# A change to a kernel

A Trainium2 kernel in Tile for eight cores. Each change is traced through the code before it is run; then its result is given, and at the end why.

## The reference

~~~python
import numpy as np
import jax
import jax.numpy as jnp
def _softmax(x, axis=-1):
    return jax.nn.softmax(x, axis=axis)
def _gelu(x):
    return jax.nn.gelu(x, approximate=True)
def _silu(x):
    return jax.nn.silu(x)
def _sigmoid(x):
    return jax.nn.sigmoid(x)
def _layernorm(x, axis=-1, eps=1e-05):
    m = jnp.mean(x, axis=axis, keepdims=True)
    v = jnp.var(x, axis=axis, keepdims=True)
    return (x - m) / jnp.sqrt(v + eps)
def _scatter_add(tgt, idx, src, axis=0):
    return tgt.at[idx].add(src)
def _segment_sum(src, seg, n):
    return jax.ops.segment_sum(src, seg, n)
kernel_name = 'mk_sandwich_d1_jaxref_r8_631e5f'
def setup_float32(seed: int=0):
    np.random.seed(seed)
    _w = jnp.asarray
    def _L0_attn_setup():
        import jax, jax.numpy as jnp
        import numpy as np
        B, N, E, HD = (4, 256, 256, 128)
        E2 = 2 * E
        EPS = 1e-06
        key = jax.random.key(0)
        ks = jax.random.split(key, 7)
        s = 0.02
        return {'x': jax.random.normal(ks[0], (B, N, E), dtype=jnp.float32), 'Wq1': jax.random.normal(ks[1], (E, HD), dtype=jnp.float32) * s, 'Wq2': jax.random.normal(ks[2], (HD, E2), dtype=jnp.float32) * s, 'Wk1': jax.random.normal(ks[3], (E, HD), dtype=jnp.float32) * s, 'Wk2': jax.random.normal(ks[4], (HD, E2), dtype=jnp.float32) * s, 'Wv': jax.random.normal(ks[5], (E, E2), dtype=jnp.float32) * s, 'Wo': jax.random.normal(ks[6], (E2, E), dtype=jnp.float32) * s, 'norm_w': jnp.ones((E2,), dtype=jnp.float32)}
    _L0_attn_in = _L0_attn_setup()
    def _L0_ffn_setup():
        import jax, jax.numpy as jnp
        import numpy as np
        N_BLOCKS = 6
        DIM = 256
        HIDDEN = 4 * DIM
        LN_EPS = 1e-05
        W_SCALE = 0.02
        def _block(x, w1, b1, w2, b2):
            h = jax.nn.gelu(jnp.einsum('bsd,hd->bsh', x, w1) + b1, approximate=False)
            return jnp.einsum('bsh,dh->bsd', h, w2) + b2 + x
        def _layernorm(x, g, b):
            mu = jnp.mean(x, axis=-1, keepdims=True)
            var = jnp.mean(jnp.square(x - mu), axis=-1, keepdims=True)
            return (x - mu) * jax.lax.rsqrt(var + LN_EPS) * g + b
        key = jax.random.key(0)
        ks = jax.random.split(key, 4)
        x = jax.random.normal(ks[0], (4, 256, DIM), dtype=jnp.float32)
        W1 = jax.random.normal(ks[1], (N_BLOCKS, HIDDEN, DIM), dtype=jnp.float32) * W_SCALE
        B1 = jnp.zeros((N_BLOCKS, HIDDEN), dtype=jnp.float32)
        W2 = jax.random.normal(ks[2], (N_BLOCKS, DIM, HIDDEN), dtype=jnp.float32) * W_SCALE
        B2 = jnp.zeros((N_BLOCKS, DIM), dtype=jnp.float32)
        LN_G = jnp.ones((N_BLOCKS - 1, DIM), dtype=jnp.float32)
        LN_B = jnp.zeros((N_BLOCKS - 1, DIM), dtype=jnp.float32)
        return {'x': x, 'W1': W1, 'B1': B1, 'W2': W2, 'B2': B2, 'LN_G': LN_G, 'LN_B': LN_B}
    _L0_ffn_in = _L0_ffn_setup()
    _d = {'L0_attn_x': _L0_attn_in['x'], 'L0_attn_Wq1': _L0_attn_in['Wq1'], 'L0_attn_Wq2': _L0_attn_in['Wq2'], 'L0_attn_Wk1': _L0_attn_in['Wk1'], 'L0_attn_Wk2': _L0_attn_in['Wk2'], 'L0_attn_Wv': _L0_attn_in['Wv'], 'L0_attn_Wo': _L0_attn_in['Wo'], 'L0_attn_norm_w': _L0_attn_in['norm_w'], 'L0_ffn_W1': _L0_ffn_in['W1'], 'L0_ffn_B1': _L0_ffn_in['B1'], 'L0_ffn_W2': _L0_ffn_in['W2'], 'L0_ffn_B2': _L0_ffn_in['B2'], 'L0_ffn_LN_G': _L0_ffn_in['LN_G'], 'L0_ffn_LN_B': _L0_ffn_in['LN_B']}
    _x0 = _d['L0_attn_x']
    _d['L0_attn_x'] = jax.random.normal(jax.random.fold_in(jax.random.key(0), 1), (4, 512, 256), dtype=_x0.dtype)
    del _x0
    return _d
def reference_float32(L0_attn_x, L0_attn_Wq1, L0_attn_Wq2, L0_attn_Wk1, L0_attn_Wk2, L0_attn_Wv, L0_attn_Wo, L0_attn_norm_w, L0_ffn_W1, L0_ffn_B1, L0_ffn_W2, L0_ffn_B2, L0_ffn_LN_G, L0_ffn_LN_B):
    def _L0_attn_ref(x, Wq1, Wq2, Wk1, Wk2, Wv, Wo, norm_w):
        import jax, jax.numpy as jnp
        import numpy as np
        B, N, E, HD = (4, 256, 256, 128)
        E2 = 2 * E
        EPS = 1e-06
        q = jax.nn.silu(x @ Wq1 @ Wq2)
        log_f_raw = x @ Wk1 @ Wk2
        v = x @ Wv
        f = jax.nn.sigmoid(log_f_raw)
        log_f = jax.nn.log_sigmoid(f)
        a = jnp.exp(log_f)
        k = 1.0 - a
        def combine(c1, c2):
            a1, b1 = c1
            a2, b2 = c2
            return (a1 * a2, a2 * b1 + b2)
        _, h = jax.lax.associative_scan(combine, (a, k * v), axis=1)
        out = q * h
        out = out * jax.lax.rsqrt(jnp.mean(out * out, axis=-1, keepdims=True) + EPS)
        out = out * norm_w
        return out @ Wo
    def _L0_ffn_ref(x, W1, B1, W2, B2, LN_G, LN_B):
        import jax, jax.numpy as jnp
        import numpy as np
        N_BLOCKS = 6
        DIM = 256
        HIDDEN = 4 * DIM
        LN_EPS = 1e-05
        W_SCALE = 0.02
        def _block(x, w1, b1, w2, b2):
            h = jax.nn.gelu(jnp.einsum('bsd,hd->bsh', x, w1) + b1, approximate=False)
            return jnp.einsum('bsh,dh->bsd', h, w2) + b2 + x
        def _layernorm(x, g, b):
            mu = jnp.mean(x, axis=-1, keepdims=True)
            var = jnp.mean(jnp.square(x - mu), axis=-1, keepdims=True)
            return (x - mu) * jax.lax.rsqrt(var + LN_EPS) * g + b
        for i in range(N_BLOCKS):
            x = _block(x, W1[i], B1[i], W2[i], B2[i])
            if i < N_BLOCKS - 1:
                x = _layernorm(x, LN_G[i], LN_B[i])
        return x
    x = L0_attn_x
    x = x + _layernorm(_L0_attn_ref(_layernorm(x, axis=-1), L0_attn_Wq1, L0_attn_Wq2, L0_attn_Wk1, L0_attn_Wk2, L0_attn_Wv, L0_attn_Wo, L0_attn_norm_w), axis=-1)
    x = x + _layernorm(_L0_ffn_ref(_layernorm(x, axis=-1), L0_ffn_W1, L0_ffn_B1, L0_ffn_W2, L0_ffn_B2, L0_ffn_LN_G, L0_ffn_LN_B), axis=-1)
    return x
_drawn_inputs = setup_float32
def setup_float32(seed=0):
    import zlib
    import numpy as np
    out = dict(_drawn_inputs(seed))
    spreads = {'L0_attn_norm_w': (1.0, 0.2),
     'L0_ffn_B1': (0.0, 0.1),
     'L0_ffn_B2': (0.0, 0.1),
     'L0_ffn_LN_G': (1.0, 0.2),
     'L0_ffn_LN_B': (0.0, 0.1)}
    factors = {'L0_attn_Wk1': 6.352, 'L0_attn_Wk2': 6.374}
    for name, (base, spread) in spreads.items():
        noise = np.random.default_rng([zlib.crc32(name.encode()), seed]).standard_normal(out[name].shape)
        drawn = base * np.exp(spread * noise) if base else spread * noise
        out[name] = jnp.asarray(drawn.astype(out[name].dtype))
    for name, factor in factors.items():
        out[name] = (out[name] * factor).astype(out[name].dtype)
    return out
def setup_inputs():
    return {k: jnp.asarray(v).astype(jnp.bfloat16) for k, v in setup_float32(0).items()}
def reference(**inputs):
    out = reference_float32(**{k: v.astype(jnp.float32) for k, v in inputs.items()})
    return jax.tree.map(lambda v: v.astype(jnp.bfloat16), out)
~~~

## The kernel

This version passes the check below.

~~~python
import numpy as np
import concourse.bass as bass
from concourse import mybir
from concourse.masks import make_identity
AF = mybir.ActivationFunctionType
ALU = mybir.AluOpType
BF = mybir.dt.bfloat16
F32 = mybir.dt.float32
CORES = ("core_a", "core_b", "hbm")
HALO = 96
NT = HALO + 256
D = 256
NB = 6
def input_shard_spec():
    return {
        "L0_attn_x": (("core_a", "core_b"), None, None),
        "L0_ffn_W1": (None, CORES, None),
        "L0_ffn_W2": (None, None, CORES),
    }
def kernel(tc, ins, outs):
    nc = tc.nc
    groups = [list(range(8))]
    x = ins["L0_attn_x"]
    out = outs[0]
    mask_src = nc.inline_tensor(
        np.concatenate([np.zeros((128, 1)), np.ones((128, 1))]).astype(np.float32), name="halo_mask")
    with (
        tc.sbuf_pool(name="const", bufs=1) as cp,
        tc.sbuf_pool(name="work", bufs=2) as wp,
        tc.psum_pool(name="ps", bufs=2) as pp,
    ):
        def ph(dtype=F32, name="h"):
            return pp.tile([128, 2, 512], F32, tag="h", name=name)
        def py(name="y"):
            return pp.tile([128, 512], F32, tag="y", name=name)
        def pt(dtype=F32, name="t"):
            return pp.tile([128, 512 if dtype == F32 else 1024], dtype, tag="t", name=name)
        half = nc.sync.partition_id() % 2
        x_sb = cp.tile([128, 2, D], BF, name="x_sb")
        x_h = cp.tile([128, D], BF, name="x_h")
        mask = cp.tile([128, 1], F32, name="mask")
        nc.sync.dma_start(out=x_sb[:], in_=x[0, bass.ds(half * 256, 256), :].rearrange("(t p) d -> p t d", p=128))
        nc.sync.dma_start(out=x_h[0:HALO, :], in_=x[0, bass.ds(half * (256 - HALO), HALO), :])
        nc.sync.dma_start(out=mask[:], in_=mask_src[bass.ds(half * 128, 128), :])
        w1s = cp.tile([128, NB, D], BF, name="w1s")
        w2s = cp.tile([128, 2, NB, 128], BF, name="w2s")
        nc.scalar.dma_start(out=w1s[:], in_=ins["L0_ffn_W1"].rearrange("n h d -> h n d"))
        for c in range(2):
            nc.scalar.dma_start(out=w2s[:, c], in_=ins["L0_ffn_W2"][:, c * 128:(c + 1) * 128, :].rearrange("n d h -> d n h"))
        wk1 = cp.tile([128, 2, 128], BF, name="wk1")
        wq1 = cp.tile([128, 2, 128], BF, name="wq1")
        wk2 = cp.tile([128, 512], BF, name="wk2")
        wq2 = cp.tile([128, 512], BF, name="wq2")
        wv = cp.tile([128, 2, 512], BF, name="wv")
        wo = cp.tile([128, 4, D], BF, name="wo")
        nc.sync.dma_start(out=wk1[:], in_=ins["L0_attn_Wk1"].rearrange("(c p) m -> p c m", p=128))
        nc.sync.dma_start(out=wk2[:], in_=ins["L0_attn_Wk2"][:, :])
        nc.sync.dma_start(out=wv[:], in_=ins["L0_attn_Wv"].rearrange("(c p) m -> p c m", p=128))
        nc.sync.dma_start(out=wq1[:], in_=ins["L0_attn_Wq1"].rearrange("(c p) m -> p c m", p=128))
        nc.sync.dma_start(out=wq2[:], in_=ins["L0_attn_Wq2"][:, :])
        nc.sync.dma_start(out=wo[:], in_=ins["L0_attn_Wo"].rearrange("(c p) m -> p c m", p=128))
        prm = cp.tile([128, 128], BF, name="prm")
        b2 = cp.tile([1, NB * D], BF, name="b2")
        nc.vector.memset(prm[:], 0.0)
        nc.sync.dma_start(out=prm[0:48, :], in_=ins["L0_ffn_B1"].rearrange("n (r p) -> (n r) p", p=128))
        nc.sync.dma_start(out=prm[48:58, :], in_=ins["L0_ffn_LN_G"].rearrange("n (r p) -> (n r) p", p=128))
        nc.sync.dma_start(out=prm[58:68, :], in_=ins["L0_ffn_LN_B"].rearrange("n (r p) -> (n r) p", p=128))
        nc.sync.dma_start(out=prm[68:72, :], in_=ins["L0_attn_norm_w"].rearrange("(r p) -> r p", p=128))
        nc.sync.dma_start(out=b2[:], in_=ins["L0_ffn_B2"].rearrange("(o n) d -> o (n d)", o=1))
        ident = cp.tile([128, 128], BF, name="ident")
        make_identity(nc, ident[:])
        nhalf = cp.tile([128, 1], F32, name="nhalf")
        nc.gpsimd.memset(nhalf[:], -0.5)
        ones = cp.tile([1, 128], BF, name="ones")
        nc.gpsimd.memset(ones[:], 1.0)
        def rstd_of(var_ap, eps, rows=128):
            r = wp.tile([128, 1], F32, name="rstd", bufs=4)
            ve = wp.tile([128, 1], F32, name="ve", bufs=4)
            nc.vector.tensor_scalar(ve[0:rows], var_ap, eps, None, op0=ALU.add)
            nc.gpsimd.tensor_tensor(r[0:rows], ve[0:rows], nhalf[0:rows], op=ALU.pow)
            return r
        def stats_of(src, rows=128):
            st = wp.tile([128, 6], F32, name="st", bufs=4)
            mv = wp.tile([128, 2], F32, name="mv", bufs=4)
            nc.vector.bn_stats(st[0:rows], src)
            nc.vector.bn_aggr(mv[0:rows], st[0:rows])
            return mv
        xnT = cp.tile([128, 2, NT], BF, name="xnT")
        tiles = [(x_h, HALO, 0), (x_sb[:, 0], 128, HALO), (x_sb[:, 1], 128, HALO + 128)]
        for j, (src, rows, col) in enumerate(tiles):
            src = src[0:rows, :]
            mv = stats_of(src, rows)
            r = rstd_of(mv[0:rows, 1:2], 1e-5, rows)
            if j == 0:
                rm = wp.tile([128, 1], F32, name="rm")
                nc.vector.tensor_tensor(rm[0:rows], r[0:rows], mask[0:rows], op=ALU.mult)
                r = rm
            xn = wp.tile([128, D], BF, name="xn", bufs=3)
            nc.vector.tensor_scalar(xn[0:rows], src, mv[0:rows, 0:1], r[0:rows], op0=ALU.subtract, op1=ALU.mult)
            p = pt(BF, name="xT")
            for c in range(2):
                nc.tensor.transpose(p[:, c * 128:c * 128 + rows], xn[0:rows, c * 128:(c + 1) * 128], ident[0:rows, 0:rows])
            nc.scalar.copy(xnT[:, :, col:col + rows], p[:, 0:256].rearrange("p (c t) -> p c t", c=2)[:, :, 0:rows])
        mineT = cp.tile([128, NB, 512], BF, name="mineT")
        pieces = [(0, 1), (1, 1), (2, 2), (4, 2)]
        every = [cp.tile([128, 8, n * 512], BF, name=f"every{i}") for i, n in pieces]
        def w_of(i):
            for (s, n), e in zip(pieces, every):
                if s <= i < s + n:
                    return e[:, :, (i - s) * 512:(i - s + 1) * 512]
        for i in range(NB):
            p = pt(BF, name="wT")
            for c in range(2):
                nc.tensor.transpose(p[:, c * 128:(c + 1) * 128], w1s[:, i, c * 128:(c + 1) * 128], ident[:])
            for c in range(2):
                nc.tensor.transpose(p[:, 256 + c * 128:256 + (c + 1) * 128], w2s[:, c, i, :], ident[:])
            nc.scalar.copy(mineT[:, i, :], p[:, 0:512])
        with tc.collective(replica_groups=groups, shared_outs=[e[:] for e in every], sems=4) as cc:
            for k, (s, n) in enumerate(pieces):
                cc.remote_dma_broadcast_einops(
                    every[k][:], mineT[:, s:s + n, :].rearrange("p n f -> p (n f)"), remote_sem=cc.sems[k],
                    repeat="R p f -> S p R f")
            for k in range(4):
                cc.wait_inc(cc.sems[k], 16, acquire=[every[k][:]])
        pc = cp.tile([128, 72], F32, name="pc")
        p = pt(BF, name="pT")
        nc.tensor.transpose(p[:, 0:128], prm[:], ident[:])
        nc.vector.tensor_copy(pc[:], p[:, 0:72])
        wos = cp.tile([128, 4, D], BF, name="wos")
        negw = cp.tile([128, 4], F32, name="negw")
        nc.vector.tensor_scalar(negw[:], pc[:, 68:72], -1.0, None, op0=ALU.mult)
        k1T = cp.tile([128, NT], BF, name="k1T")
        q1T = cp.tile([128, 256], BF, name="q1T")
        p = py(name="k1p")
        for c in range(2):
            nc.tensor.matmul(p[:, 0:NT], wk1[:, c], xnT[:, c, :], start=c == 0, stop=c == 1)
        nc.vector.tensor_copy(k1T[:], p[:, 0:NT])
        p = py(name="q1p")
        for c in range(2):
            nc.tensor.matmul(p[:, 0:256], wq1[:, c], xnT[:, c, HALO:NT], start=c == 0, stop=c == 1)
        nc.vector.tensor_copy(q1T[:], p[:, 0:256])
        oT = cp.tile([128, 4, 256], BF, name="oT")
        for c in range(4):
            cs = slice(c * 128, (c + 1) * 128)
            kv_ps = ph(name="kvp")
            nc.tensor.matmul(kv_ps[:, 0, 0:NT], wk2[:, cs], k1T[:], start=True, stop=True)
            for e in range(2):
                nc.tensor.matmul(kv_ps[:, 1, 0:NT], wv[:, e, cs], xnT[:, e, :], start=e == 0, stop=e == 1)
            q_ps = py(name="qp")
            nc.tensor.matmul(q_ps[:, 0:256], wq2[:, cs], q1T[:], start=True, stop=True)
            f = wp.tile([128, NT], F32, name="f")
            a = wp.tile([128, NT], F32, name="a")
            kv = wp.tile([128, NT], F32, name="kv")
            h = wp.tile([128, NT], BF, name="hscan")
            sq = wp.tile([128, 256], F32, name="sq")
            q = wp.tile([128, 256], BF, name="q")
            nc.scalar.activation(f[:], kv_ps[:, 0, 0:NT], AF.Sigmoid)
            nc.scalar.activation(a[:], f[:], AF.Sigmoid)
            nc.scalar.activation(sq[:], q_ps[:, 0:256], AF.Sigmoid)
            nc.vector.scalar_tensor_tensor(kv[:], a[:], 1.0, kv_ps[:, 1, 0:NT], op0=ALU.subtract, op1=ALU.mult)
            nc.vector.tensor_tensor_scan(h[:], a[:], kv[:], 0.0, op0=ALU.mult, op1=ALU.add)
            nc.vector.tensor_tensor(q[:], sq[:], q_ps[:, 0:256], op=ALU.mult)
            nc.vector.tensor_tensor(oT[:, c, :], q[:], h[:, HALO:NT], op=ALU.mult)
        for c in range(4):
            nc.vector.tensor_scalar(wos[:, c], wo[:, c], negw[:, c:c + 1], None, op0=ALU.mult)
        x1 = [None, None]
        xT = [None, None]
        def to_T(xn, gi):
            p = pt(BF, name="xnp")
            for c in range(2):
                nc.tensor.transpose(p[:, c * 128:(c + 1) * 128], xn[:, c * 128:(c + 1) * 128], ident[:])
            t = wp.tile([128, 2, 128], BF, name="xT", bufs=4)
            if gi is None:
                nc.vector.tensor_copy(t[:].rearrange("p c t -> p (c t)"), p[:, 0:256])
            else:
                for c in range(2):
                    g = pc[:, 48 + gi * 2 + c:49 + gi * 2 + c]
                    b = pc[:, 58 + gi * 2 + c:59 + gi * 2 + c]
                    if c == 0:
                        nc.vector.tensor_scalar(t[:, c], p[:, 0:128], g, b, op0=ALU.mult, op1=ALU.add)
                    else:
                        nc.scalar.activation(t[:, c], p[:, 128:256], AF.Identity, scale=g, bias=b)
            return t
        def attn_out(j):
            js = slice(j * 128, (j + 1) * 128)
            p = py(name="att")
            for c in range(4):
                nc.tensor.matmul(p[:, 0:256], oT[:, c, js], wos[:, c], start=c == 0, stop=c == 3)
            g = pt(name="gram")
            for c in range(4):
                nc.tensor.matmul(g[:, 0:128], oT[:, c, js], oT[:, c, js], start=c == 0, stop=c == 3)
            junk = wp.tile([128, 128], F32, name="junk")
            ms = wp.tile([128, 1], F32, name="ms")
            nc.vector.tensor_tensor_reduce(junk[:], g[:, 0:128], ident[:], op0=ALU.mult, op1=ALU.add,
                                           scale=1.0, scalar=0.0, accum_out=ms[:])
            mv = stats_of(p[:, 0:256])
            v2 = wp.tile([128, 1], F32, name="v2")
            nc.vector.scalar_tensor_tensor(v2[:], ms[:], 1e-5 / 512, mv[:, 1:2], op0=ALU.mult, op1=ALU.add)
            r = rstd_of(v2[:], 1e-11)
            z = wp.tile([128, D], F32, name="z")
            nc.vector.tensor_scalar(z[:], p[:, 0:256], mv[:, 0:1], r[:], op0=ALU.subtract, op1=ALU.mult)
            xo = cp.tile([128, D], F32, name=f"x1_{j}")
            nc.vector.tensor_tensor(xo[:], z[:], x_sb[:, j], op=ALU.add)
            x1[j] = xo
            mv = stats_of(xo[:])
            r = rstd_of(mv[:, 1:2], 1e-5)
            xn = wp.tile([128, D], BF, name="xnf", bufs=3)
            nc.vector.tensor_scalar(xn[:], xo[:], mv[:, 0:1], r[:], op0=ALU.subtract, op1=ALU.mult)
            xT[j] = to_T(xn, None)
        def ffn(i, j):
            w = w_of(i)
            hp = ph(name="hp")
            hv = hp[:].rearrange("p b (c t) -> p (b c) t", c=4)
            t = xT[j]
            hT = wp.tile([128, 8, 128], BF, name="hT")
            for r in range(8):
                for c in range(2):
                    nc.tensor.matmul(hv[:, r], w[:, r, c * 128:(c + 1) * 128], t[:, c], start=c == 0, stop=c == 1)
            for r in range(8):
                nc.scalar.activation(hT[:, r], hv[:, r], AF.Gelu, bias=pc[:, i * 8 + r:i * 8 + r + 1])
            y = py(name="yf")
            nc.tensor.matmul(y[:, 0:256], ones[:], b2[:, i * D:(i + 1) * D], start=True, stop=False)
            for c in range(2):
                nc.tensor.matmul(y[:, c * 128:(c + 1) * 128], t[:, c], ident[:], start=False, stop=False)
            for r in range(8):
                nc.tensor.matmul(y[:, 0:256], hT[:, r], w[:, r, 256:512], start=False, stop=r == 7)
            return y
        def ln(i, j, y):
            mv = stats_of(y[:, 0:256])
            r = rstd_of(mv[:, 1:2], 1e-5)
            xn = wp.tile([128, D], BF, name="xnf", bufs=3)
            nc.vector.tensor_scalar(xn[:], y[:, 0:256], mv[:, 0:1], r[:], op0=ALU.subtract, op1=ALU.mult)
            xT[j] = to_T(xn, i)
        o_mine = cp.tile([128, 2, D], BF, name="o_mine")
        o_all = [cp.tile([128, 8, D], BF, name=f"o_all{j}") for j in range(2)]
        def final(j, y):
            mv = stats_of(y[:, 0:256])
            r = rstd_of(mv[:, 1:2], 1e-5)
            z = wp.tile([128, D], F32, name="z")
            nc.vector.tensor_scalar(z[:], y[:, 0:256], mv[:, 0:1], r[:], op0=ALU.subtract, op1=ALU.mult)
            nc.vector.tensor_tensor(o_mine[:, j], z[:], x1[j][:], op=ALU.add)
        for j in range(2):
            attn_out(j)
        for i in range(NB):
            for j in range(2):
                y = ffn(i, j)
                if i < NB - 1:
                    ln(i, j, y)
                else:
                    final(j, y)
        with tc.collective(replica_groups=groups, shared_outs=[o[:] for o in o_all], sems=2) as cc:
            for j in range(2):
                cc.remote_dma_broadcast_einops(o_all[j][:], o_mine[:, j], remote_sem=cc.sems[j], repeat="R p f -> S p R f")
            for j in range(2):
                cc.wait_inc(cc.sems[j], 16, acquire=[o_all[j][:]])
        ov = out.rearrange("b (h t p) d -> t p (b h) d", t=2, p=128)
        for j in range(2):
            nc.sync.dma_start(out=ov[j], in_=o_all[j][:])
~~~

## The check

Each version is built for the chip and then run in the instruction-level simulator with its race detector on. The run must end, and the outputs must be finite and agree with the reference within bounds. A version can fail by a data race, a semaphore race, a deadlock, NaN or inf, wrong values, a read of memory that it has not written, or a refusal by the build. The simulator fills memory that was never written with NaN and refuses most reads of bytes that still belong to an earlier tile. Tile gives a tile its slot at its first write; tiles of one tag take their slots in the order in which the code first writes them, while other ready work may be reordered; a deadlock over slots is found when the kernel is built.

## Change 1, to the kernel above

~~~diff
--- before.py
+++ after.py
@@ -16,7 +16,9 @@
         "L0_attn_x": (("core_a", "core_b"), None, None),
         "L0_ffn_W1": (None, CORES, None),
         "L0_ffn_W2": (None, None, CORES),
+        "L0_ffn_B1": (None, CORES),
     }
+PW = 514
 def kernel(tc, ins, outs):
     nc = tc.nc
     groups = [list(range(8))]
@@ -29,7 +31,7 @@
         tc.sbuf_pool(name="work", bufs=2) as wp,
         tc.psum_pool(name="ps", bufs=2) as pp,
     ):
-        def ph(dtype=F32, name="h"):
+        def ph(name="h"):
             return pp.tile([128, 2, 512], F32, tag="h", name=name)
         def py(name="y"):
             return pp.tile([128, 512], F32, tag="y", name=name)
@@ -39,96 +41,90 @@
         x_sb = cp.tile([128, 2, D], BF, name="x_sb")
         x_h = cp.tile([128, D], BF, name="x_h")
         mask = cp.tile([128, 1], F32, name="mask")
-        nc.sync.dma_start(out=x_sb[:], in_=x[0, bass.ds(half * 256, 256), :].rearrange("(t p) d -> p t d", p=128))
-        nc.sync.dma_start(out=x_h[0:HALO, :], in_=x[0, bass.ds(half * (256 - HALO), HALO), :])
-        nc.sync.dma_start(out=mask[:], in_=mask_src[bass.ds(half * 128, 128), :])
         w1s = cp.tile([128, NB, D], BF, name="w1s")
         w2s = cp.tile([128, 2, NB, 128], BF, name="w2s")
-        nc.scalar.dma_start(out=w1s[:], in_=ins["L0_ffn_W1"].rearrange("n h d -> h n d"))
-        for c in range(2):
-            nc.scalar.dma_start(out=w2s[:, c], in_=ins["L0_ffn_W2"][:, c * 128:(c + 1) * 128, :].rearrange("n d h -> d n h"))
         wk1 = cp.tile([128, 2, 128], BF, name="wk1")
         wq1 = cp.tile([128, 2, 128], BF, name="wq1")
         wk2 = cp.tile([128, 512], BF, name="wk2")
         wq2 = cp.tile([128, 512], BF, name="wq2")
         wv = cp.tile([128, 2, 512], BF, name="wv")
         wo = cp.tile([128, 4, D], BF, name="wo")
-        nc.sync.dma_start(out=wk1[:], in_=ins["L0_attn_Wk1"].rearrange("(c p) m -> p c m", p=128))
-        nc.sync.dma_start(out=wk2[:], in_=ins["L0_attn_Wk2"][:, :])
+        prm = cp.tile([32, 128], BF, name="prm")
+        bbc = cp.tile([128, 5 * D], BF, name="bbc")
+        brow = cp.tile([128, NB * D], BF, name="brow")
+        nc.vector.memset(prm[:], 0.0)
+        nc.vector.memset(brow[:].bitcast(F32), 0.0)
+        nc.sync.dma_start(out=x_sb[:], in_=x[0, bass.ds(half * 256, 256), :].rearrange("(t p) d -> p t d", p=128))
+        nc.sync.dma_start(out=x_h[0:HALO, :], in_=x[0, bass.ds(half * (256 - HALO), HALO), :])
+        nc.sync.dma_start(out=mask[:], in_=mask_src[bass.ds(half * 128, 128), :])
+        nc.scalar.dma_start(out=wk1[:], in_=ins["L0_attn_Wk1"].rearrange("(c p) m -> p c m", p=128))
+        nc.scalar.dma_start(out=wk2[:], in_=ins["L0_attn_Wk2"][:, :])
+        nc.scalar.dma_start(out=prm[6:16, :], in_=ins["L0_ffn_LN_G"].rearrange("n (r p) -> (n r) p", p=128))
+        nc.scalar.dma_start(out=prm[16:20, :], in_=ins["L0_attn_norm_w"].rearrange("(r p) -> r p", p=128))
+        nc.scalar.dma_start(out=prm[0:6, :], in_=ins["L0_ffn_B1"][:, :])
         nc.sync.dma_start(out=wv[:], in_=ins["L0_attn_Wv"].rearrange("(c p) m -> p c m", p=128))
         nc.sync.dma_start(out=wq1[:], in_=ins["L0_attn_Wq1"].rearrange("(c p) m -> p c m", p=128))
         nc.sync.dma_start(out=wq2[:], in_=ins["L0_attn_Wq2"][:, :])
+        nc.sync.dma_start(out=w1s[:], in_=ins["L0_ffn_W1"].rearrange("n h d -> h n d"))
+        for c in range(2):
+            nc.sync.dma_start(out=w2s[:, c], in_=ins["L0_ffn_W2"][:, c * 128:(c + 1) * 128, :].rearrange("n d h -> d n h"))
+        nc.sync.dma_start(out=bbc[:], in_=ins["L0_ffn_LN_B"].rearrange("(o n) d -> o (n d)", o=1).partition_broadcast(128))
+        nc.sync.dma_start(out=brow[0:1, :], in_=ins["L0_ffn_B2"].rearrange("(o n) d -> o (n d)", o=1))
+        nc.sync.dma_start(out=brow[1:2, D:], in_=ins["L0_ffn_LN_B"].rearrange("(o n) d -> o (n d)", o=1))
         nc.sync.dma_start(out=wo[:], in_=ins["L0_attn_Wo"].rearrange("(c p) m -> p c m", p=128))
-        prm = cp.tile([128, 128], BF, name="prm")
-        b2 = cp.tile([1, NB * D], BF, name="b2")
-        nc.vector.memset(prm[:], 0.0)
-        nc.sync.dma_start(out=prm[0:48, :], in_=ins["L0_ffn_B1"].rearrange("n (r p) -> (n r) p", p=128))
-        nc.sync.dma_start(out=prm[48:58, :], in_=ins["L0_ffn_LN_G"].rearrange("n (r p) -> (n r) p", p=128))
-        nc.sync.dma_start(out=prm[58:68, :], in_=ins["L0_ffn_LN_B"].rearrange("n (r p) -> (n r) p", p=128))
-        nc.sync.dma_start(out=prm[68:72, :], in_=ins["L0_attn_norm_w"].rearrange("(r p) -> r p", p=128))
-        nc.sync.dma_start(out=b2[:], in_=ins["L0_ffn_B2"].rearrange("(o n) d -> o (n d)", o=1))
         ident = cp.tile([128, 128], BF, name="ident")
         make_identity(nc, ident[:])
         nhalf = cp.tile([128, 1], F32, name="nhalf")
         nc.gpsimd.memset(nhalf[:], -0.5)
-        ones = cp.tile([1, 128], BF, name="ones")
-        nc.gpsimd.memset(ones[:], 1.0)
-        def rstd_of(var_ap, eps, rows=128):
+        quarter = cp.tile([128, 1], F32, name="quarter")
+        nc.gpsimd.memset(quarter[:], 0.25)
+        hlf = cp.tile([128, 1], F32, name="hlf")
+        nc.gpsimd.memset(hlf[:], 0.5)
+        ones2 = cp.tile([128, 128], BF, name="ones2")
+        nc.gpsimd.memset(ones2[:], 0.0)
+        nc.gpsimd.memset(ones2[0:2, :], 1.0)
+        warm = cp.tile([128, 1], F32, name="warm")
+        nc.scalar.activation(warm[:], hlf[:], AF.Silu)
+        stats = []
+        for k in range(4):
+            st = cp.tile([128, 9], F32, name=f"st{k}")
+            nc.gpsimd.memset(st[:, 6:8], 0.0)
+            nc.gpsimd.memset(st[:, 8:9], 256 * 1e-5)
+            stats.append(st)
+        scount = [0]
+        def rpow(v, rows=128):
             r = wp.tile([128, 1], F32, name="rstd", bufs=4)
-            ve = wp.tile([128, 1], F32, name="ve", bufs=4)
-            nc.vector.tensor_scalar(ve[0:rows], var_ap, eps, None, op0=ALU.add)
-            nc.gpsimd.tensor_tensor(r[0:rows], ve[0:rows], nhalf[0:rows], op=ALU.pow)
+            nc.gpsimd.tensor_tensor(r[0:rows], v, nhalf[0:rows], op=ALU.pow)
             return r
-        def stats_of(src, rows=128):
-            st = wp.tile([128, 6], F32, name="st", bufs=4)
+        def stats_of(src, rows=128, eps=True):
+            st = stats[scount[0] % 4]
+            scount[0] += 1
             mv = wp.tile([128, 2], F32, name="mv", bufs=4)
-            nc.vector.bn_stats(st[0:rows], src)
-            nc.vector.bn_aggr(mv[0:rows], st[0:rows])
+            nc.vector.bn_stats(st[0:rows, 0:6], src)
+            nc.vector.bn_aggr(mv[0:rows], st[0:rows, 0:9 if eps else 6])
             return mv
-        xnT = cp.tile([128, 2, NT], BF, name="xnT")
-        tiles = [(x_h, HALO, 0), (x_sb[:, 0], 128, HALO), (x_sb[:, 1], 128, HALO + 128)]
-        for j, (src, rows, col) in enumerate(tiles):
-            src = src[0:rows, :]
+        def normed(src, rows=128, msk=None):
             mv = stats_of(src, rows)
-            r = rstd_of(mv[0:rows, 1:2], 1e-5, rows)
-            if j == 0:
-                rm = wp.tile([128, 1], F32, name="rm")
-                nc.vector.tensor_tensor(rm[0:rows], r[0:rows], mask[0:rows], op=ALU.mult)
-                r = rm
+            r = rpow(mv[0:rows, 1:2], rows)
+            xc = wp.tile([128, D], BF, name="xc", bufs=3)
+            nc.vector.tensor_scalar(xc[0:rows], src, mv[0:rows, 0:1], None, op0=ALU.subtract)
             xn = wp.tile([128, D], BF, name="xn", bufs=3)
-            nc.vector.tensor_scalar(xn[0:rows], src, mv[0:rows, 0:1], r[0:rows], op0=ALU.subtract, op1=ALU.mult)
-            p = pt(BF, name="xT")
+            if msk is None:
+                nc.vector.tensor_scalar(xn[0:rows], xc[0:rows], r[0:rows], None, op0=ALU.mult)
+            else:
+                nc.vector.tensor_scalar(xn[0:rows], xc[0:rows], r[0:rows], msk, op0=ALU.mult, op1=ALU.mult)
+            return xn
+        def transposed(xn, rows=128):
+            p = pt(BF, name="xTp")
             for c in range(2):
                 nc.tensor.transpose(p[:, c * 128:c * 128 + rows], xn[0:rows, c * 128:(c + 1) * 128], ident[0:rows, 0:rows])
+            return p
+        xnT = cp.tile([128, 2, NT], BF, name="xnT")
+        tiles = [(x_sb[:, 0], 128, HALO, None), (x_sb[:, 1], 128, HALO + 128, None), (x_h, HALO, 0, mask)]
+        for j, (src, rows, col, msk) in enumerate(tiles):
+            xn = normed(src[0:rows, :], rows, None if msk is None else msk[0:rows])
+            p = transposed(xn, rows)
             nc.scalar.copy(xnT[:, :, col:col + rows], p[:, 0:256].rearrange("p (c t) -> p c t", c=2)[:, :, 0:rows])
-        mineT = cp.tile([128, NB, 512], BF, name="mineT")
-        pieces = [(0, 1), (1, 1), (2, 2), (4, 2)]
-        every = [cp.tile([128, 8, n * 512], BF, name=f"every{i}") for i, n in pieces]
-        def w_of(i):
-            for (s, n), e in zip(pieces, every):
-                if s <= i < s + n:
-                    return e[:, :, (i - s) * 512:(i - s + 1) * 512]
-        for i in range(NB):
-            p = pt(BF, name="wT")
-            for c in range(2):
-                nc.tensor.transpose(p[:, c * 128:(c + 1) * 128], w1s[:, i, c * 128:(c + 1) * 128], ident[:])
-            for c in range(2):
-                nc.tensor.transpose(p[:, 256 + c * 128:256 + (c + 1) * 128], w2s[:, c, i, :], ident[:])
-            nc.scalar.copy(mineT[:, i, :], p[:, 0:512])
-        with tc.collective(replica_groups=groups, shared_outs=[e[:] for e in every], sems=4) as cc:
-            for k, (s, n) in enumerate(pieces):
-                cc.remote_dma_broadcast_einops(
-                    every[k][:], mineT[:, s:s + n, :].rearrange("p n f -> p (n f)"), remote_sem=cc.sems[k],
-                    repeat="R p f -> S p R f")
-            for k in range(4):
-                cc.wait_inc(cc.sems[k], 16, acquire=[every[k][:]])
-        pc = cp.tile([128, 72], F32, name="pc")
-        p = pt(BF, name="pT")
-        nc.tensor.transpose(p[:, 0:128], prm[:], ident[:])
-        nc.vector.tensor_copy(pc[:], p[:, 0:72])
-        wos = cp.tile([128, 4, D], BF, name="wos")
-        negw = cp.tile([128, 4], F32, name="negw")
-        nc.vector.tensor_scalar(negw[:], pc[:, 68:72], -1.0, None, op0=ALU.mult)
         k1T = cp.tile([128, NT], BF, name="k1T")
         q1T = cp.tile([128, 256], BF, name="q1T")
         p = py(name="k1p")
@@ -139,8 +135,50 @@
         for c in range(2):
             nc.tensor.matmul(p[:, 0:256], wq1[:, c], xnT[:, c, HALO:NT], start=c == 0, stop=c == 1)
         nc.vector.tensor_copy(q1T[:], p[:, 0:256])
+        pc = cp.tile([128, 32], F32, name="pc")
+        gd = cp.tile([128, 10, 128], BF, name="gd")
+        negw = cp.tile([128, 4], F32, name="negw")
+        wos = cp.tile([128, 4, D], BF, name="wos")
+        def params():
+            p = pt(BF, name="pT")
+            nc.tensor.transpose(p[:, 0:32], prm[:], ident[0:32, 0:32])
+            nc.vector.tensor_copy(pc[:], p[:, 0:32])
+            nc.vector.tensor_scalar(negw[:], pc[:, 16:20], -0.5, None, op0=ALU.mult)
+        mineT = cp.tile([128, NB, PW], BF, name="mineT")
+        pieces = [(0, 1), (1, 1), (2, 2), (4, 2)]
+        every = [cp.tile([128, 8, n * PW], BF, name=f"every{i}") for i, n in pieces]
+        def w_of(i):
+            for (s, n), e in zip(pieces, every):
+                if s <= i < s + n:
+                    return e[:, :, (i - s) * PW:(i - s + 1) * PW]
+        def prep(i):
+            p = pt(BF, name="wT")
+            for c in range(2):
+                nc.tensor.transpose(p[:, c * 128:(c + 1) * 128], w1s[:, i, c * 128:(c + 1) * 128], ident[:])
+            for c in range(2):
+                nc.tensor.transpose(p[:, 256 + c * 128:256 + (c + 1) * 128], w2s[:, c, i, :], ident[:])
+            bias = mineT[:, i, 512:514].bitcast(F32)
+            if i == 0:
+                nc.scalar.copy(mineT[:, i, 0:512], p[:, 0:512])
+                nc.vector.tensor_copy(bias, pc[:, 0:1])
+            else:
+                nc.scalar.copy(mineT[:, i, 256:512], p[:, 256:512])
+                for c in range(2):
+                    g = pc[:, 4 + i * 2 + c:5 + i * 2 + c]
+                    nc.vector.tensor_scalar(mineT[:, i, c * 128:(c + 1) * 128], p[:, c * 128:(c + 1) * 128], g, None, op0=ALU.mult)
+                junk = wp.tile([128, D], BF, name="junkb")
+                nc.vector.tensor_tensor_reduce(junk[:], w1s[:, i, :], bbc[:, (i - 1) * D:i * D], op0=ALU.mult, op1=ALU.add,
+                                               scale=1.0, scalar=pc[:, i:i + 1], accum_out=bias)
+                for c in range(2):
+                    g = pc[:, 4 + i * 2 + c:5 + i * 2 + c]
+                    nc.vector.tensor_scalar(gd[:, (i - 1) * 2 + c], ident[:], g, None, op0=ALU.mult)
+        def send(cc, k):
+            s, n = pieces[k]
+            cc.remote_dma_broadcast_einops(
+                every[k][:].bitcast(F32), mineT[:, s:s + n, :].rearrange("p n f -> p (n f)").bitcast(F32), remote_sem=cc.sems[k],
+                repeat="R p f -> S p R f")
         oT = cp.tile([128, 4, 256], BF, name="oT")
-        for c in range(4):
+        def att_c(c):
             cs = slice(c * 128, (c + 1) * 128)
             kv_ps = ph(name="kvp")
             nc.tensor.matmul(kv_ps[:, 0, 0:NT], wk2[:, cs], k1T[:], start=True, stop=True)
@@ -149,38 +187,47 @@
             q_ps = py(name="qp")
             nc.tensor.matmul(q_ps[:, 0:256], wq2[:, cs], q1T[:], start=True, stop=True)
             f = wp.tile([128, NT], F32, name="f")
+            f2 = wp.tile([128, NT], F32, name="f2")
             a = wp.tile([128, NT], F32, name="a")
             kv = wp.tile([128, NT], F32, name="kv")
             h = wp.tile([128, NT], BF, name="hscan")
-            sq = wp.tile([128, 256], F32, name="sq")
             q = wp.tile([128, 256], BF, name="q")
-            nc.scalar.activation(f[:], kv_ps[:, 0, 0:NT], AF.Sigmoid)
-            nc.scalar.activation(a[:], f[:], AF.Sigmoid)
-            nc.scalar.activation(sq[:], q_ps[:, 0:256], AF.Sigmoid)
-            nc.vector.scalar_tensor_tensor(kv[:], a[:], 1.0, kv_ps[:, 1, 0:NT], op0=ALU.subtract, op1=ALU.mult)
+            nc.scalar.activation(f[:], kv_ps[:, 0, 0:NT], AF.Tanh, scale=0.5)
+            nc.scalar.activation(f2[:], f[:], AF.Tanh, scale=0.25, bias=quarter[:])
+            if c % 2:
+                nc.vector.tensor_scalar(a[:], f2[:], 0.5, 0.5, op0=ALU.mult, op1=ALU.add)
+            else:
+                nc.scalar.activation(a[:], f2[:], AF.Identity, scale=0.5, bias=hlf[:])
+            nc.scalar.activation(q[:], q_ps[:, 0:256], AF.Silu)
+            nc.vector.scalar_tensor_tensor(kv[:], f2[:], 1.0, kv_ps[:, 1, 0:NT], op0=ALU.subtract, op1=ALU.mult)
             nc.vector.tensor_tensor_scan(h[:], a[:], kv[:], 0.0, op0=ALU.mult, op1=ALU.add)
-            nc.vector.tensor_tensor(q[:], sq[:], q_ps[:, 0:256], op=ALU.mult)
-            nc.vector.tensor_tensor(oT[:, c, :], q[:], h[:, HALO:NT], op=ALU.mult)
+            eng = nc.vector if c == 3 else nc.gpsimd
+            eng.tensor_tensor(oT[:, c, :], q[:], h[:, HALO:NT], op=ALU.mult)
+        with tc.collective(replica_groups=groups, shared_outs=[e[:] for e in every], sems=4) as cc:
+            params()
+            prep(0)
+            send(cc, 0)
+            prep(1)
+            send(cc, 1)
+            for c in range(4):
+                att_c(c)
+            prep(2)
+            prep(3)
+            send(cc, 2)
+            prep(4)
+            prep(5)
+            send(cc, 3)
+            for k in range(4):
+                cc.wait_inc(cc.sems[k], 16, acquire=[every[k][:]])
         for c in range(4):
             nc.vector.tensor_scalar(wos[:, c], wo[:, c], negw[:, c:c + 1], None, op0=ALU.mult)
         x1 = [None, None]
         xT = [None, None]
-        def to_T(xn, gi):
-            p = pt(BF, name="xnp")
-            for c in range(2):
-                nc.tensor.transpose(p[:, c * 128:(c + 1) * 128], xn[:, c * 128:(c + 1) * 128], ident[:])
+        def to_xT(j, xn):
+            p = transposed(xn)
             t = wp.tile([128, 2, 128], BF, name="xT", bufs=4)
-            if gi is None:
-                nc.vector.tensor_copy(t[:].rearrange("p c t -> p (c t)"), p[:, 0:256])
-            else:
-                for c in range(2):
-                    g = pc[:, 48 + gi * 2 + c:49 + gi * 2 + c]
-                    b = pc[:, 58 + gi * 2 + c:59 + gi * 2 + c]
-                    if c == 0:
-                        nc.vector.tensor_scalar(t[:, c], p[:, 0:128], g, b, op0=ALU.mult, op1=ALU.add)
-                    else:
-                        nc.scalar.activation(t[:, c], p[:, 128:256], AF.Identity, scale=g, bias=b)
-            return t
+            nc.vector.tensor_copy(t[:].rearrange("p c t -> p (c t)"), p[:, 0:256])
+            xT[j] = t
         def attn_out(j):
             js = slice(j * 128, (j + 1) * 128)
             p = py(name="att")
@@ -189,63 +236,57 @@
             g = pt(name="gram")
             for c in range(4):
                 nc.tensor.matmul(g[:, 0:128], oT[:, c, js], oT[:, c, js], start=c == 0, stop=c == 3)
+            mv = stats_of(p[:, 0:256], eps=False)
             junk = wp.tile([128, 128], F32, name="junk")
             ms = wp.tile([128, 1], F32, name="ms")
             nc.vector.tensor_tensor_reduce(junk[:], g[:, 0:128], ident[:], op0=ALU.mult, op1=ALU.add,
-                                           scale=1.0, scalar=0.0, accum_out=ms[:])
-            mv = stats_of(p[:, 0:256])
+                                           scale=1.0, scalar=2048e-6, accum_out=ms[:])
             v2 = wp.tile([128, 1], F32, name="v2")
-            nc.vector.scalar_tensor_tensor(v2[:], ms[:], 1e-5 / 512, mv[:, 1:2], op0=ALU.mult, op1=ALU.add)
-            r = rstd_of(v2[:], 1e-11)
+            nc.vector.scalar_tensor_tensor(v2[:], ms[:], 1e-5 / 2048, mv[:, 1:2], op0=ALU.mult, op1=ALU.add)
+            r = rpow(v2[:])
             z = wp.tile([128, D], F32, name="z")
-            nc.vector.tensor_scalar(z[:], p[:, 0:256], mv[:, 0:1], r[:], op0=ALU.subtract, op1=ALU.mult)
+            nc.vector.tensor_scalar(z[:], p[:, 0:256], mv[:, 0:1], None, op0=ALU.subtract)
             xo = cp.tile([128, D], F32, name=f"x1_{j}")
-            nc.vector.tensor_tensor(xo[:], z[:], x_sb[:, j], op=ALU.add)
+            nc.vector.scalar_tensor_tensor(xo[:], z[:], r[:], x_sb[:, j], op0=ALU.mult, op1=ALU.add)
             x1[j] = xo
-            mv = stats_of(xo[:])
-            r = rstd_of(mv[:, 1:2], 1e-5)
-            xn = wp.tile([128, D], BF, name="xnf", bufs=3)
-            nc.vector.tensor_scalar(xn[:], xo[:], mv[:, 0:1], r[:], op0=ALU.subtract, op1=ALU.mult)
-            xT[j] = to_T(xn, None)
-        def ffn(i, j):
-            w = w_of(i)
-            hp = ph(name="hp")
-            hv = hp[:].rearrange("p b (c t) -> p (b c) t", c=4)
-            t = xT[j]
-            hT = wp.tile([128, 8, 128], BF, name="hT")
-            for r in range(8):
-                for c in range(2):
-                    nc.tensor.matmul(hv[:, r], w[:, r, c * 128:(c + 1) * 128], t[:, c], start=c == 0, stop=c == 1)
-            for r in range(8):
-                nc.scalar.activation(hT[:, r], hv[:, r], AF.Gelu, bias=pc[:, i * 8 + r:i * 8 + r + 1])
-            y = py(name="yf")
-            nc.tensor.matmul(y[:, 0:256], ones[:], b2[:, i * D:(i + 1) * D], start=True, stop=False)
-            for c in range(2):
-                nc.tensor.matmul(y[:, c * 128:(c + 1) * 128], t[:, c], ident[:], start=False, stop=False)
-            for r in range(8):
-                nc.tensor.matmul(y[:, 0:256], hT[:, r], w[:, r, 256:512], start=False, stop=r == 7)
-            return y
-        def ln(i, j, y):
-            mv = stats_of(y[:, 0:256])
-            r = rstd_of(mv[:, 1:2], 1e-5)
-            xn = wp.tile([128, D], BF, name="xnf", bufs=3)
-            nc.vector.tensor_scalar(xn[:], y[:, 0:256], mv[:, 0:1], r[:], op0=ALU.subtract, op1=ALU.mult)
-            xT[j] = to_T(xn, i)
+            return normed(xo[:])
         o_mine = cp.tile([128, 2, D], BF, name="o_mine")
         o_all = [cp.tile([128, 8, D], BF, name=f"o_all{j}") for j in range(2)]
         def final(j, y):
             mv = stats_of(y[:, 0:256])
-            r = rstd_of(mv[:, 1:2], 1e-5)
+            r = rpow(mv[:, 1:2])
             z = wp.tile([128, D], F32, name="z")
-            nc.vector.tensor_scalar(z[:], y[:, 0:256], mv[:, 0:1], r[:], op0=ALU.subtract, op1=ALU.mult)
-            nc.vector.tensor_tensor(o_mine[:, j], z[:], x1[j][:], op=ALU.add)
-        for j in range(2):
-            attn_out(j)
-        for i in range(NB):
-            for j in range(2):
-                y = ffn(i, j)
+            nc.vector.tensor_scalar(z[:], y[:, 0:256], mv[:, 0:1], None, op0=ALU.subtract)
+            nc.vector.scalar_tensor_tensor(o_mine[:, j], z[:], r[:], x1[j][:], op0=ALU.mult, op1=ALU.add)
+        xn0 = attn_out(0)
+        to_xT(0, xn0)
+        pend = attn_out(1)
+        E = mybir.EngineType
+        with tc.manual_schedule(engines={E.PE, E.Activation, E.DVE}):
+            for s in range(2 * NB):
+                i, j = s // 2, s % 2
+                w = w_of(i)
+                hp = ph(name="hp")
+                hv = hp[:].rearrange("p b (c t) -> p (b c) t", c=4)
+                t = xT[j]
+                hT = wp.tile([128, 8, 128], BF, name="hT")
+                for r in range(8):
+                    for c in range(2):
+                        nc.tensor.matmul(hv[:, r], w[:, r, c * 128:(c + 1) * 128], t[:, c], start=c == 0, stop=c == 1)
+                for r in range(8):
+                    nc.scalar.activation(hT[:, r], hv[:, r], AF.Gelu, bias=w[:, r, 512:514].bitcast(F32))
+                y = py(name="yf")
+                nc.tensor.matmul(y[:, 0:256], ones2[:], brow[:, i * D:(i + 1) * D], start=True, stop=False)
+                for c in range(2):
+                    nc.tensor.matmul(y[:, c * 128:(c + 1) * 128], t[:, c], ident[:] if i == 0 else gd[:, (i - 1) * 2 + c],
+                                     start=False, stop=False)
+                for r in range(8):
+                    nc.tensor.matmul(y[:, 0:256], hT[:, r], w[:, r, 256:512], start=False, stop=r == 7)
+                    if r == 4 and pend is not None:
+                        to_xT(1 - j, pend)
+                        pend = None
                 if i < NB - 1:
-                    ln(i, j, y)
+                    pend = normed(y[:, 0:256])
                 else:
                     final(j, y)
         with tc.collective(replica_groups=groups, shared_outs=[o[:] for o in o_all], sems=2) as cc:
~~~

### Trace

1. The diff, in order.
- Shard spec: `L0_ffn_B1` is sharded on axis 1. `PW = 514`.
- Tiles and loads: `prm` shrinks to [32,128]; `bbc` and `brow` are new; loads move between queues.
- Constants: `quarter`, `hlf`, `ones2`, `warm`, and four persistent `st{k}` tiles of 9 columns.
- `rpow`, `stats_of`, `normed`, `transposed` replace the old norm code; new tag `xc`.
- `params`, `prep`, `send`: `mineT` rows of 514, `gd`, a bias packed as fp32 in two bf16 columns.
- `att_c`: Tanh and Silu forms, tag `f2`, some products on GpSimd, inside the collective.
- `attn_out`, `final`: new scale constants. FFN: `manual_schedule`, with `pend` transposed after r == 4.

2. Shapes of the small parameters. B1 is [6,1024]; over eight cores that is [6,128], and `prm[0:6, :]` matches. LN_G gives 5*2 = 10 rows at 6:16, and norm_w gives 4 rows at 16:20. Rows 20:32 are zero from the memset. The transpose [32,128] to `p[:, 0:32]` uses `ident[0:32, 0:32]`, and `pc` is [128,32]. For i=1,c=0 the gain is column 4+2+0 = 6; for i=5,c=1 it is 15. `negw` reads 16:20. The indices agree.

3. Are all bytes of `mineT` written before a send? For i=0, 0:512 comes from ScalarE and 512:514 from the copy of `pc[:, 0:1]`. For i=1..5, 256:512, two blocks of 128 and the accumulated `bias` cover all 514. The offset of the bias is 1028*i + 1024 bytes, always a multiple of 4. In `every`, row r of piece 2 starts at r*2056 bytes and its second layer is 1028 further on, so the fp32 view is aligned. Fp32 sizes are n*257 on both sides. The [128,1] read `w[:, r, 512:514].bitcast(F32)` names core r's bias, matching hidden block r.

4. Is the folded layer norm the same function? The next block needs W1(g*xn + b) + B1. `p` holds W1 transposed, with d on partitions, so a per-partition g is right. The reduce forms W1 row times b, seeded by `pc[:, i:i+1]`, B1. `bbc[:, (i-1)*D:i*D]` covers 0:256 for i=1 and 1024:1280 for i=5, its last column. The residual is `t` times `gd[(i-1)*2+c]`, a diagonal of g; indices 0 to 9 are all written. `brow` row 0 is B2, row 1 from column 256 is LN_B, and the first 256 of row 1 are zero. `ones2` has ones on two rows only and `brow` is zeroed on the rest, so K=128 adds nothing unwritten.

5. The reduce's operands: both inputs are in SBUF starting at partition 0, the accumulator is fp32 and the seed is a [128,1] fp32 pointer. The page on VectorE scalar operands in the Trainium skill describes such pointer scalars; whether this builder takes one in the `scalar` slot is not on the printed lines. The bf16 `junk` is the discarded elementwise output; the sum goes to fp32.

6. The epsilon trick. `bn_stats` writes columns 0:6 and columns 6:9 stay (0, 0, 256e-5). If each triple is count, mean, count*variance, the combined variance is (M2 + 256e-5)/256 = var + 1e-5, with total count 256. The Trainium skill does not state the triple's layout. `eps=False` uses six columns. Reuse of `st{k}` after four calls writes only 0:6, and Tile orders that behind the earlier aggregate.

7. Attention algebra. sigmoid(z) = 0.5 + 0.5 tanh(z/2), so a = 0.5 + 0.5 tanh(0.25 + 0.25 tanh(z/2)); the code has scale 0.25, bias 0.25, then 0.5 and 0.5. `kv` uses f2 - 1 = 2(a - 1), so h is doubled with a sign, and `negw` is -0.5 w, which cancels both. The gram is 4 times larger: (2048e-6 + 4S)*1e-5/2048 = 1e-11 + S*1e-5/512, the old value. `scalar_tensor_tensor` has one PSUM input. The GpSimd product reads `q` and `h`, both SBUF, so the skill's ban on GpSimd touching PSUM is not met.

8. Halo. The mask moves from `rm` to a second pointer scalar in the normalising multiply, `msk[0:rows]`, fp32 like `r`. Half 0 multiplies by zero on finite data; `xnT` columns 0:96, 96:224 and 224:352 are all written before `k1p`.

9. Do the sends and waits make a cycle? `send(cc, k)` depends on `prep` of its own layers, with no dependence on a `cc.wait_inc`. The waits follow all four sends in the code, 16 on each of four separate semaphores. Attention between sends 1 and 2 needs no `every` tile. Later `prep` calls write other rows of `mineT` than those in flight. No cycle shows.

10. Does the fixed order on PE, ScalarE and VectorE block? Step s=0: `t = xT[0]`, r == 4 transposes `pend` of tile 1, end makes `pend` for tile 0. Step 1 uses `xT[1]` and transposes tile 0. Step 10 transposes tile 1 from step 9 and ends in `final(0)`; step 11 has `pend` None and uses `xT[1]`. The PE transpose waits on VectorE's `normed` of the earlier step, whose GpSimd power depends only on y of that step. VectorE's copy to `xT` precedes `normed(s)` in code, and its transposes precede r = 5. No mutual wait.

11. Slots and banks. Tag h takes 2*2 banks, y 2, t 2: eight. y of step s needs the slot of s-2, whose readers ran in `normed(s-2)`. `xc` and `xn` have three slots with at most two live in the FFN steps; `xT` has four. The interposed transpose writes the t bank, so its bit clear cannot touch the open y group; in `hp` each group closes before the next start in its bank. `y` opens with `start=True` over 256 columns and all later adds stay inside them.

12. Loads. `prm` and `brow` are zeroed by VectorE before the row DMAs, tracked on the same tiles. `bbc` uses `partition_broadcast(128)` on a [1,1280] view; the exact resulting shape depends on the builder. `brow[1:2, D:]` is 1280 wide, as is the source. `warm` reads `hlf` after its memset. One extra bf16 rounding in `xc` is small beside existing bf16 roundings.

13. Weighing: no certain fault was found. The riskiest new access is the packed bias read through `every`, closed by `accum_out=bias` and the 514-wide send. The remaining doubt lies in builder acceptance of the pointer seed, the 9-column aggregate and the broadcast view. The forecast is a pass.

Verdict before the run: it passes the check (chance of passing: 77 in 100).

### Result

The version passed the check.

## Why change 1 passed

A near version produced NaN or inf:

~~~text
concourse.bass_interp.WorkerFailure: Worker process crashed during simulation: 1 (exit code 1), 2 (exit code 1), 3 (exit code 1), 6 (exit code 1), 7 (exit code 1), 8 (exit code 1)
Worker 1 raised bass_rust.NonfiniteError: mineT_221 has 1 nan elements, 0.0015199416342412452%
(The other workers' errors are in this exception's `raised`, and on stderr.)
~~~

From that version to this one:

~~~diff
--- before.py
+++ after.py
@@ -176,5 +176,5 @@
             s, n = pieces[k]
             cc.remote_dma_broadcast_einops(
-                every[k][:], mineT[:, s:s + n, :].rearrange("p n f -> p (n f)"), remote_sem=cc.sems[k],
+                every[k][:].bitcast(F32), mineT[:, s:s + n, :].rearrange("p n f -> p (n f)").bitcast(F32), remote_sem=cc.sems[k],
                 repeat="R p f -> S p R f")
         oT = cp.tile([128, 4, 256], BF, name="oT")
~~~

The riskiest place is the bias packed into `mineT`. `mineT` is bf16, yet `bias = mineT[:, i, 512:514].bitcast(F32)` puts one fp32 number in two bf16 columns. Its low 16 bits are arbitrary mantissa bits, and read as bf16 some patterns are NaN. The send stays clean because both source and destination are viewed with `.bitcast(F32)`, so the bias pair is read as the finite number that was written; a pair of finite bf16 weights is a finite fp32 too, since the exponent lies in one of them.

The near version differs only there: it sent the tiles as bf16. Its message is "mineT_221 has 1 nan elements, 0.0015199416342412452%". One in 128*514 = 65792 is that percentage, so the read covered one layer, a piece with n = 1. Layer 0 copies `pc[:, 0:1]`, a bf16 B1 widened to fp32 whose low half is zero; layer 1's bias is an accumulated sum. The NaN is therefore likely in layer 1's low half; the message names no column.

The rule, that a transfer's source is tested for finiteness in the dtype of its view, comes from the message and this difference, not from a skill page. A same-dtype copy would probably move the same bits on a chip; not run. The fp32 view fits because 514 is even and every offset, such as 1028*i + 1024 bytes, is a multiple of 4.

The trace in hindsight. The forecast was right. Step 3 decided it in part: it found the packed bias, the 4-byte alignment and the n*257 fp32 sizes, but never asked what the bits would be as bf16. Step 13 named that access, yet credited "`accum_out=bias` and the 514-wide send", both of which the near version also has; the `.bitcast(F32)` on the send separates them. One slip: step 1's "`attn_out`, `final`: new scale constants", since `final` gains none; only `attn_out` does. Steps 5, 6 and 12 left builder behaviour open: the pointer seed, the 9-column aggregate and the broadcast view. The pass settles these for the build and the simulator, not for the chip.

To carry over. When a change packs fp32 values into a bf16 tile, check that each transfer reading those columns views them as fp32, on aligned offsets and even widths, since the simulator tests finiteness in the dtype of the view.
